# A change to a kernel

A Trainium2 kernel in raw Bass for eight cores. Each change is traced through the code before it is run; then its result is given, and at the end why.

## The inputs

From the reference program:

~~~python
kernel_name = 'mk_seq_preln_d1_jaxref_1024_4da2b6'
~~~

The reference program's inputs, by name, type and shape, before any split over the cores:

~~~text
L0_attn_hidden_states: float32 [8, 2048, 1024]
L0_attn_Wq: float32 [1024, 1024]
L0_attn_bq: float32 [1024]
L0_attn_Wk: float32 [1024, 1024]
L0_attn_bk: float32 [1024]
L0_attn_Wv: float32 [1024, 1024]
L0_attn_bv: float32 [1024]
L0_attn_Wo: float32 [1024, 1024]
L0_attn_bo: float32 [1024]
L0_ffn_wqkv: float32 [2, 1024, 1536]
L0_ffn_q_scale: float32 [2, 64]
L0_ffn_k_scale: float32 [2, 64]
L0_ffn_wo: float32 [2, 512, 1024]
L0_ffn_ln_g: float32 [2, 1024]
L0_ffn_ln_b: float32 [2, 1024]
L0_ffn_w1: float32 [2, 1024, 5460]
L0_ffn_b1: float32 [2, 5460]
L0_ffn_w2: float32 [2, 2730, 1024]
L0_ffn_b2: float32 [2, 1024]
~~~

## The kernel

This version passes the check below. Parts that the changes do not touch are left out, as marked.

~~~python
import contextlib
import numpy as np
import ml_dtypes
import concourse.bass as bass
import concourse.mybir as mybir
from concourse.bass_utils import run_bass_kernel_spmd
F32 = mybir.dt.float32
BF16 = mybir.dt.bfloat16
AF = mybir.ActivationFunctionType
ALU = mybir.AluOpType
AX = mybir.AxisListType
BF = ml_dtypes.bfloat16
N = 2048
DM = 1024
NT = 16
# ... lines 16 to 42 left out
def _inner_xpos_tables():
# ... lines 44 to 50 left out
    scale = base[None, :] ** power[:, None]
    scale = np.concatenate([scale, scale], -1)
    return (np.cos(freqs) * scale, np.sin(freqs) * scale,
            np.cos(freqs) / scale, np.sin(freqs) / scale)
# ... lines 55 to 65 left out
def host_constants():
# ... lines 67 to 76 left out
    c["mats"] = np.concatenate([np.eye(128), _two_heads(R_O.T), _two_heads(_rot_half_mat().T),
                                _two_heads(np.ones((64, 64))), np.full((128, 128), 1.0 / DM)],
# ... lines 79 to 134 left out
    def up(self, *key, by=1):
        self.count += by
        self.table[key] = self.count
        return self.handle, by
    def at(self, *key):
        return self.handle, self.table[key] if self.known else 1
# ... lines 141 to 149 left out
FIRST_UNIT = (0, 3, 8, 13)
LAST_UNIT = (2, 7, 12, 17)
def build_program(values, known):
# ... lines 153 to 172 left out
    stack = contextlib.ExitStack()
    def SB(name, shape, dt, where=stack):
        return where.enter_context(nc.sbuf_tensor(name, shape, dt)).ap()
    def PSUM(name, shape, dt):
        return stack.enter_context(nc.psum_tensor(name, shape, dt)).ap()
    def sem(name):
        return Sem(stack.enter_context(nc.semaphore(name)), values.setdefault(name, {}), known)
    def ring(name, n):
        return [sem(f"{name}{i}") for i in range(n)]
    with stack:
        SC = [PSUM("SC0", [128, 1024], F32), PSUM("SC1", [128, 1024], F32)]
        CX = PSUM("CX", [128, 1024], F32)
        FL = PSUM("FL", [128, 1024], F32)
        BANK = [t[:, h * 512:(h + 1) * 512] for t in (SC[0], SC[1], CX, FL) for h in range(2)]
        mats = SB("mats", [128, 640], BF16); matsf = SB("matsf", [128, 256], F32)
        idb, R_OT, R_IT, hsum, mean = [mats[:, i * 128:(i + 1) * 128] for i in range(5)]
        idf, swap = matsf[:, 0:128], matsf[:, 128:256]
        par = SB("params", [128, 160], F32)
        bq_sb, bk_sb = par[:, 0:8], par[:, 8:16]
        layers = lambda a, n: par[:, a:a + 2 * n].rearrange("p (l n) -> p l n", l=2)
# ... lines 193 to 198 stand in the diff
        nmean = SB("nmean", [128, 2], F32); nmr = SB("nmr", [128, 2], F32); lnv = SB("lnv", [128, 2], F32); rstd = SB("rstd", [128, 2], F32)
        qmax = SB("qmax", [128, 8], F32); qk2 = SB("qk2", [128, 2], F32)
        pmax = SB("pmax", [128, 4], F32); negB = SB("negB", [128, 2], F32)
        smax = SB("smax", [128, 4], F32); negBi = SB("negBi", [128, 2], F32)
        outer = contextlib.ExitStack()
        va = SB("va", [128, NT, 8, 3, 64], BF16, outer)
        qT = [SB(f"qT{i}", [128, N], BF16, outer) for i in range(2)]
        kT = [SB(f"kT{i}", [128, N], BF16, outer) for i in range(2)]
        SB("pad0", [128, 64], BF16, outer)
        hT = SB("hT", [128, DC, N], BF16, outer)
        SB("pad1", [128, 32], BF16, outer)
        cosO = SB("cosO", [128, N], BF16, outer); sinO = SB("sinO", [128, N], BF16, outer)
        qraw = [SB(f"qraw{i}", [128, 512], BF16, outer) for i in range(2)]
        sq = [SB(f"sq{i}", [128, 512], BF16, outer) for i in range(2)]
        t1 = [SB(f"t1_{i}", [128, 512], F32, outer) for i in range(2)]
        fourth = contextlib.ExitStack()
        xt3 = SB("xt3", [128, 1024], F32, fourth)
        fourth.close()
        t2 = [SB(f"t2_{i}", [128, 512], F32, outer) for i in range(2)]
        b_rep = SB("b_rep", [128, 1024], F32, outer)
        first = contextlib.ExitStack()
        wqk0 = SB("wqk0", [128, 2, 1024], BF16, first)
        first.close()
        E = [SB(f"E{i}", [128, 1024], BF16, outer) for i in range(4)]
# ... lines 223 to 228 stand in the diff
        SB("pad2", [128, 1024], BF16, outer)
        qks = SB("qks", [128, 256], F32, outer); qka = SB("qka", [128, 256], F32, outer)
        tiles = contextlib.ExitStack()
        xt = [SB(f"xt{i}", [128, 1024], F32, tiles) for i in range(3)]
        tiles.close()
        wqk = [SB(f"wqk{i + 1}", [128, 2, 1024], BF16, outer) for i in range(3)]
        outer.close()
        inner = contextlib.ExitStack()
        xfT = SB("xfT", [128, DC, 2052], F32, inner)
        xb = SB("xb", [128, DC, 2052], BF16, inner)
        tab = contextlib.ExitStack()
        cq8 = SB("cq8", [128, N], BF16, tab); sq8 = SB("sq8", [128, N], BF16, tab)
        ckb = SB("ckb", [128, N], BF16, tab); skb = SB("skb", [128, N], BF16, tab)
        tab.close()
# ... lines 243 to 245 left out
        att = contextlib.ExitStack()
        CAi = SB("CAi", [128, 512], F32, att); CBi = SB("CBi", [128, 512], F32, att)
        rdi = SB("rdi", [128, 512], F32, att)
        qri = [SB(f"qri{i}", [128, 512], BF16, att) for i in range(2)]
        wvi_st = contextlib.ExitStack()
        wvi = SB("wvi", [128, DC, 512], BF16, wvi_st)
        wvi_st.close()
        Ei = [SB(f"Ei{i}", [128, 2, 512], BF16, att) for i in range(4)]
        att.close()
        fin = contextlib.ExitStack()
        xr = [SB(f"xr{i}", [128, 1024], F32, fin) for i in range(4)]
        fin.close()
        hn = SB("hn", [128, DC, 1024], BF16, inner)
        vst = contextlib.ExitStack()
        last = contextlib.ExitStack()
# ... lines 261 to 264 left out
        last.close()
        vi = SB("vi", [128, 4, NT, 3, 64], BF16, vst)
        cxi = SB("cxi", [128, 4, N], BF16, vst)
        more = contextlib.ExitStack()
        w1 += [SB(f"w1_{i}", [128, 1024], BF16, more) for i in (5, 6)]
        more.close()
        qi1 = SB("qi1", [128, N], BF16, vst)
        wst = contextlib.ExitStack()
        qi0 = SB("qi0", [128, N], BF16, wst); ki0 = SB("ki0", [128, N], BF16, wst)
        wst.close()
        woi = SB("woi", [128, 4, 1024], BF16, vst)
        more = contextlib.ExitStack()
        w1 += [SB("w1_7", [128, 1024], BF16, more)]
        more.close()
# ... lines 279 to 281 left out
        vst.close()
# ... lines 283 to 286 left out
        rot_st = contextlib.ExitStack()
# ... lines 288 to 291 left out
        rot_st.close()
# ... lines 293 to 295 left out
        inner.close()
# ... lines 297 to 300 left out
        cst = sem("const_loaded"); idl = sem("idb_loaded"); ini = sem("memset_done"); vones = sem("va_ones")
        x_ld = ring("x_loaded", 8)
        bst = sem("row_stats"); rlv = sem("row_lnvar"); rrs = sem("row_rstd"); h_rdy = sem("h_ready")
        h_tp = sem("h_transposed"); hT_ev = sem("hT_evicted")
        wv_ld = ring("wv_loaded", 8); v_mm = sem("v_mm"); v_ev = sem("v_evicted")
        bvr = sem("bv_loaded")
# ... lines 307 to 310 left out
        def sp_ln1(e):
# ... lines 312 to 319 left out
            e.dma_start(b_rep, dw["bv_rep"]).then_inc(*bvr.up("bv", by=16))
# ... lines 321 to 327 left out
            e.dma_start(matsf, dconst["matsf"]).then_inc(*cst.up("matsf", by=16))
            e.dma_start(qks, dw["qks_rep"]).then_inc(*cst.up("all", by=16))
            for t in range(8, NT):
                sp_x_tile(e, t)
        V_ORDER = ([(t, 0) for t in range(4)] + [(t, 1) for t in range(4)]
                   + [(t, h) for t in range(4, NT) for h in range(2)])
        V_STEP = {th: n for n, th in enumerate(V_ORDER)}
        def dve_row_stats(e, ph, t, src):
            if t >= 2:
                e.wait_ge(*h_rdy.at(t - 2) if ph == 0 else h0_rdy.at(t - 2))
            for i in range(2):
                e.bn_stats(bns[:, t % 2, i * 6:(i + 1) * 6],
# ... lines 340 to 357 stand in the diff
            for t in range(NT + 5):
                if t < NT:
                    e.wait_ge(*x_ld[t % 8].at(t))
                    dve_row_stats(e, 0, t, XS[t % 8])
                s, r = divmod(t - 6, 4)
                for j in (2 * s, 2 * s + 1):
                    if r == 0 and 0 <= s < 4:
                        dve_qk_raw(e, 0, j)
                    elif r == 1 and 0 <= s < 4:
                        dve_qk_sin(e, 0, j)
                    elif r == 2 and 0 <= s < 4:
                        dve_qk_max(e, 0, j)
                if 5 <= t < NT + 5:
                    if t == 5:
                        e.wait_ge(*bvr.at("bv"))
                    dve_v_evict(e, 2 * t - 10)
                    dve_v_evict(e, 2 * t - 9)
            dve_bound(e, 0)
        def dve_v_evict(e, n):
            t, h = V_ORDER[n]
            e.wait_ge(*v_mm.at(n))
            pairs = lambda a: a.rearrange("p (a d) -> p a d", a=8)
            e.tensor_tensor(va[:, t, :, 2 * h, :], pairs(BANK[n % 4]), pairs(b_rep[:, h * 512:(h + 1) * 512]),
                            ALU.add).then_inc(*v_ev.up(n))
        def act_ln1(e):
            e.wait_ge(*ini.at("ln125"))
            e.activation(lnv[:, 0:1], eps5, AF.Ln).then_inc(*rlv.up("tables"))
# ... lines 385 to 397 stand in the diff
                                 scale=rstd[:, i:i + 1]).then_inc(*h_rdy.up(t))
                if t >= 1:
                    e.wait_ge(*h_tp.at(t - 1))
                    e.copy(hT[:, :, (t - 1) * 128:t * 128],
                           TP1[(t - 1) % 2].rearrange("p (c n) -> p c n", c=DC)).then_inc(*hT_ev.up(t - 1))
            act_bound(e, 0)
        TP1 = [BANK[4].bitcast(BF16), BANK[5].bitcast(BF16)]
        def pool_ln1(e):
            for h in range(2):
                for c in range(0, DC, 2):
                    e.dma_start(wvo[:, c:c + 2, h * 512:(h + 1) * 512],
                                dw["wv_r"][c:c + 2, :, h * 512:(h + 1) * 512].rearrange("c p n -> p c n")
# ... lines 410 to 421 left out
            vones.up("ones", by=0)
            for c in range(DC):
                if c == 0:
                    e.wait_ge(*v_mm.at(2 * NT - 1))
# ... lines 426 to 437 left out
        def pe_ln1(e):
            e.wait_ge(*idl.at("idb"))
            for t in range(NT + 4):
# ... lines 441 to 444 left out
                if t < NT:
# ... lines 446 to 452 left out
                if 3 <= t < NT + 3:
# ... lines 454 to 463 left out
        qk_mm = sem("qk_mm"); qk_raw = sem("qk_raw"); qk_rot = sem("qk_rot"); qk_sin = sem("qk_sin")
        qk_sq = sem("qk_squared"); qk_nrm = sem("qk_norm"); qk_max = sem("qk_max"); qk_out = sem("qk_out")
        bd_q = sem("bound_qk"); bd_p = sem("bound_prod"); bd_sw = sem("bound_swap")
        bd_m = sem("bound_max"); bd_l = sem("bound_ln"); bd_e = sem("bound_exp"); bd_n = sem("bound_neg")
        wo_ld = sem("wo_loaded")
# ... lines 469 to 493 left out
        def dve_qk_raw(e, g, j):
# ... lines 495 to 499 left out
            e.tensor_scalar(qraw[i], FLB[i], b, None, ALU.add, ALU.bypass).then_inc(*qk_raw.up(g, j, 0))
# ... lines 501 to 504 left out
            e.scalar_tensor_tensor(t1[i], FLB[i], b, cosO[:, s * 512:(s + 1) * 512], ALU.add,
                                   ALU.mult).then_inc(*qk_raw.up(g, j, 1))
# ... lines 507 to 509 left out
        def dve_qk_sin(e, g, j):
            s, i = divmod(j, 2)
            e.wait_ge(*qk_rot.at(g, j))
            e.tensor_tensor(t2[i], FLB[i], sinO[:, s * 512:(s + 1) * 512],
                            ALU.mult).then_inc(*qk_sin.up(g, j))
        def pool_qk_square(e, g, j):
# ... lines 516 to 521 left out
            e.tensor_tensor(sq[i], qraw[i], qraw[i], ALU.mult).then_inc(*qk_sq.up(g, j))
        def pool_qk_sum(e, g, j):
# ... lines 524 to 527 left out
            e.tensor_tensor((qT, kT)[i][g % 2][:, s * 512:(s + 1) * 512], t1[i], t2[i],
                            ALU.add).then_inc(*qk_out.up(g, j))
# ... lines 530 to 540 left out
        def dve_bound(e, g):
# ... lines 542 to 549 left out
            e.tensor_tensor(pmax[:, 0:1], qk2[:, 0:1], qk2[:, 1:2], ALU.mult).then_inc(*bd_p.up(g))
# ... lines 551 to 555 left out
            e.tensor_scalar(negB[:, g % 2:g % 2 + 1], pmax[:, 3:4], -1.0, None, ALU.mult,
                            ALU.bypass).then_inc(*bd_n.up(g))
# ... lines 558 to 560 left out
        def act_bound(e, g):
            e.wait_ge(*bd_m.at(g))
            e.activation(pmax[:, 2:3], pmax[:, 1:2], AF.Ln).then_inc(*bd_l.up(g))
            e.wait_ge(*bd_l.at(g))
            e.activation(pmax[:, 3:4], pmax[:, 2:3], AF.Exp, bias=ln125, scale=0.5).then_inc(*bd_e.up(g))
        sc_mm = sem("scores"); ex = sem("exp"); cx_mm = sem("ctx_mm"); cx_ev = sem("ctx_evicted")
        dn_a = sem("den_a_moved"); dn_b = sem("den_b_moved"); dn_r = sem("den_recip"); cx_out = sem("ctx_out")
        def pe_score(e, g, n):
            s, kc = divmod(n, 16)
# ... lines 570 to 573 left out
            for h in range(2):
                p = slice(64 * h, 64 * h + 64)
                m = e.matmul(SC[n % 2][:, h * 512:(h + 1) * 512], kT[g % 2][p, kc * 128:(kc + 1) * 128],
# ... lines 577 to 580 left out
        def pe_ctx(e, g, n):
            s, kc = divmod(n, 16)
            e.wait_ge(*ex.at(g, n))
            for h in range(2):
                if kc == 0 and (g or s):
                    e.wait_ge(*cx_ev.at(*((g, s - 1) if s else (g - 1, 3)), h))
                m = e.matmul(CX[:, h * 512:(h + 1) * 512], v_ones(va, kc, g, h),
                             E[n % 4][:, h * 512:(h + 1) * 512], start=kc == 0, stop=kc == 15)
            if kc == 15:
                m.then_inc(*cx_mm.up(g, s))
        def pe_outer(e):
            e.wait_ge(*v_ev.at(2 * NT - 1))
            e.wait_ge(*vones.at("ones"))
# ... lines 594 to 616 left out
        def act_exp(e, g, n):
# ... lines 618 to 620 left out
            e.activation(E[n % 4], SC[n % 2], AF.Exp, bias=negB[:, g % 2:g % 2 + 1],
                         scale=0.125).then_inc(*ex.up(g, n))
# ... lines 623 to 636 left out
        def dve_ctx_evict(e, g, s):
            e.wait_ge(*cx_mm.at(g, s))
            if g or s:
                e.wait_ge(*cx_out.at(*(g, s - 1, 1) if s else (g - 1, 3, 1)))
            e.tensor_copy(CA, CX[:, 0:512]).then_inc(*cx_ev.up(g, s, 0))
            e.tensor_copy(CB, CX[:, 512:1024]).then_inc(*cx_ev.up(g, s, 1))
        def dve_ctx_recip(e, g, s, part):
            e.wait_ge(*dn_a.at(g, s))
            e.wait_ge(*dn_b.at(g, s))
            c = slice(part * 128, (part + 1) * 128)
            e.reciprocal(rden[:, c], lden[:, c]).then_inc(*dn_r.up(g, s, part))
        def dve_ctx_scale(e, g, s):
            e.wait_ge(*dn_r.at(g, s, 3))
            for h, c in ((0, CA), (1, CB)):
                p = slice(64 * h, 64 * h + 64)
                e.tensor_tensor(ctxT[p, g, s * 512:(s + 1) * 512], c[p, :], rden[p, :],
                                ALU.mult).then_inc(*cx_out.up(g, s, h))
# ... lines 654 to 683 left out
        bor = sem("bo_loaded"); xbo = sem("x_plus_bo"); wo_mm = sem("wo_mm"); x1 = sem("x1_sum")
        x1_st = ring("x1_stored", 4); xo_ld = ring("x_again", 4); h0_rdy = sem("h0_ready"); h0_tp = sem("h0_transposed")
        xf_ev = sem("xf_evicted"); xb_rdy = sem("xb_ready"); col0 = sem("col0_zero")
        tab_ld = sem("tables_loaded")
        def sp_tables(e, l):
            for sb, nm in ((cq8, "cq8"), (sq8, "sq8"), (ckb, "ckb"), (skb, "skb")):
                e.dma_start(sb, dconst[nm]).then_inc(*tab_ld.up(l, by=16))
        XT = xt + [xt3]
        def sp_x_again(e, t):
            if t >= 4:
                e.wait_ge(*x1_st[t % 4].at(t - 4))
                e.wait_ge(*h0_rdy.at(t - 4))
            e.dma_start(XT[t % 4], x_d[t * 128:(t + 1) * 128, :]).then_inc(*xo_ld[t % 4].up(t, by=16))
        def sp_oproj(e):
            e.wait_ge(*v_ev.at(2 * NT - 1))
            e.dma_start(b_rep, dw["bo_rep"]).then_inc(*bor.up("bo", by=16))
            for g in range(DC):
# ... lines 701 to 717 stand in the diff
            pool_wvi(e, 0)
# ... lines 719 to 729 stand in the diff
                    e.tensor_copy(xb[:, :, n:n + 128], xfT[:, :, n:n + 128]).then_inc(*xb_rdy.up(t - 3))
        def pe_oproj(e):
            for t in range(NT + 2):
                if t < NT:
                    for h in range(2):
                        if t >= 2:
                            e.wait_ge(*x1.at(t - 2, h))
                        if t % 4 == 0 and h == 0:
                            e.wait_ge(*cx_out.at(7, t // 4, 1))
                        for c in range(DC):
                            if t == 0 and h == 0:
                                e.wait_ge(*wo_ld.at(DC - 1))
                            m = e.matmul(SC[t % 2][:, h * 512:(h + 1) * 512], ctxT[:, c, t * 128:(t + 1) * 128],
                                         wvo[:, c, h * 512:(h + 1) * 512], start=c == 0, stop=c == 7)
                        m.then_inc(*wo_mm.up(t, h))
                if t >= 2:
                    e.wait_ge(*h0_rdy.at(t - 2))
                    if t >= 4:
                        e.wait_ge(*xf_ev.at(t - 4, 1))
                    elif t == 2:
# ... lines 750 to 779 stand in the diff
                        n = 1 + (t - 2) * 128
                        e.copy(xfT[:, 4 * i:4 * i + 4, n:n + 128],
                               (CX, FL)[t % 2][:, i * 512:(i + 1) * 512].rearrange(
                                   "p (c n) -> p c n", c=4)).then_inc(*xf_ev.up(t - 2, i))
# ... lines 784 to 790 stand in the diff
        nbi = sem("inner_bound")
        def dve_inner_bound(e):
            e.wait_ge(*cst.at("all"))
            e.tensor_scalar(qka, qks, -1.0, None, ALU.mult, ALU.bypass).then_inc(*nbi.up("neg"))
            e.wait_ge(*nbi.at("neg"))
            e.tensor_tensor(qka, qka, qks, ALU.max).then_inc(*nbi.up("abs"))
            e.wait_ge(*nbi.at("abs"))
            e.tensor_reduce(smax, qka.rearrange("p (a d) -> p a d", a=4), AX.X,
                            ALU.max).then_inc(*nbi.up("max"))
            e.wait_ge(*nbi.at("max"))
            e.scalar_tensor_tensor(negBi, smax[:, 0:4:2], -8.0, smax[:, 1:4:2], ALU.mult,
                                   ALU.mult).then_inc(*nbi.up("all"))
        def pool_wvi(e, l):
            for c in range(DC):
                e.dma_start(wvi[:, c, :], dw["wv_i"][l, c]).then_inc(*wvi_ld.up(l, by=16))
        def pool_wqi(e, l, h):
            p, i = divmod(h, 2)
            if h >= 3:
                e.wait_ge(*qi_mm.at(l, (h - 3) // 2, 6 + (h - 3) % 2))
            slot = (8 * l + h) % 3
            e.dma_start(wqi[slot], dw["wqkv_qk"][l, 4 * i + p]).then_inc(*wqi_ld[slot].up(l, h, by=16))
        def pool_woi(e, l):
# ... lines 813 to 824 stand in the diff
                    e.wait_ge(*x1.at(NT - 1, 1))
                e.wait_ge(*xb_rdy.at(t))
            elif t == 0:
                e.wait_ge(*w2_xb.at(l - 1, 0, 7, 1))
            elif t == 8:
                e.wait_ge(*w2_xb.at(l - 1, 1, 7, 1))
            if t >= 4:
                e.wait_ge(*(vi_evA, vi_evB)[t % 2].at(l, t - 4))
            for c in range(DC):
                if t == 0 and c == 0:
                    e.wait_ge(*wvi_ld.at(l))
                m = e.matmul(BANK[t % 4], XB(c, t * 128, 128), wvi[:, c, :], start=c == 0, stop=c == 7)
            m.then_inc(*vi_mm.up(l, t))
        def vi_parts(t):
            return vi[:, :, t, 0:3:2, :], BANK[t % 4].rearrange("p (h a d) -> p a h d", h=2, a=4)
# ... lines 840 to 847 left out
        def pe_qi_proj(e, l, p, j, c0, c1):
            s, i = divmod(j, 2)
            before = prev_pair(l, p, j)
            if c0 == 0:
                if j < 2:
                    e.wait_ge(*wqi_ld[(8 * l + j % 2 + 2 * p) % 3].at(l, 2 * p + i))
                    if p == 0:
                        e.wait_ge(*(w2_add.at(l - 1, 1, 7, 1) if l else xf_ev.at(NT - 1, 1)))
# ... lines 856 to 869 left out
        def dve_qi_raw(e, l, p, j):
# ... lines 871 to 877 left out
            e.scalar_tensor_tensor(u1[i], FLB[i], (qs_sb, ks_sb)[i][:, l:l + 1],
                                   (cq8, ckb)[i][:, s * 512:(s + 1) * 512], ALU.mult,
                                   ALU.mult).then_inc(*qi_raw.up(l, p, j))
# ... lines 881 to 883 left out
        def dve_qi_sin(e, l, p, j):
# ... lines 885 to 889 left out
            e.scalar_tensor_tensor(u2[i], FLB[i], (qsr_sb, ksr_sb)[i][:, l:l + 1],
                                   (sq8, skb)[i][:, s * 512:(s + 1) * 512], ALU.mult,
                                   ALU.mult).then_inc(*qi_sin.up(l, p, j))
        def pool_qi_square(e, l, p, j):
# ... lines 894 to 897 left out
            e.tensor_tensor(sqi[j % 2], qri[j % 2], qri[j % 2], ALU.mult).then_inc(*qi_sq.up(l, p, j))
# ... lines 899 to 902 left out
        def act_qi_rnorm(e, l, p, j):
# ... lines 904 to 907 left out
            e.activation(rn[j % 2], FLB[j % 2], AF.Ln, bias=eps18).then_inc(*qi_ln.up(l, p, j))
            e.wait_ge(*qi_ln.at(l, p, j))
            e.activation(rn[j % 2], rn[j % 2], AF.Exp, scale=-0.5).then_inc(*qi_rn.up(l, p, j))
        def pool_qi_sum(e, l, p, j):
            e.wait_ge(*qi_sin.at(l, p, j))
            e.tensor_tensor(u1[j % 2], u1[j % 2], u2[j % 2], ALU.add).then_inc(*qi_sum.up(l, p, j))
        def dve_qi_out(e, l, p, j):
# ... lines 915 to 919 left out
            e.tensor_tensor((qi, ki)[i][p % 2][:, s * 512:(s + 1) * 512], u1[i], rn[i],
                            ALU.mult).then_inc(*qi_out.up(l, p, j))
# ... lines 922 to 961 left out
        si_mm = sem("inner_scores"); ei = sem("inner_exp"); msk = sem("inner_masked")
        ci_mm = sem("inner_ctx_mm"); ci_ev = sem("inner_ctx_evicted"); di_l = sem("inner_den_ln")
        di_r = sem("inner_den_recip"); ci_out = sem("inner_ctx_out")
        wi_mm = sem("inner_wo_mm"); wi_add = sem("inner_wo_added"); wi_xb = sem("inner_wo_xb")
        wi_xa = sem("inner_wo_xb_act")
        def unit(M):
            p, m = divmod(M, 18)
            s, u = SLICE_UNITS[m]
            parts = [(4 * (s - (w == "prev")) + c, q0, n, col, w)
                     for w, c, q0, n, col in (UNITS if s else UNITS0)[u]]
            width = max(col + n for _, _, n, col, _ in parts)
            return p, m, s, parts, width
        def exps(M):
            return (El if M >= 54 else Ei)[M % 4]
        def ctx_bufs(p):
            return (CAl, CBl, rdl) if p == 3 else (CAi, CBi, rdi)
        def pe_iscore(e, l, M):
            p, m, s, parts, width = unit(M)
            if M >= 2:
                e.wait_ge(*ei.at(l, M - 2))
            else:
                e.wait_ge(*vi_evA.at(l, NT - 2))
                e.wait_ge(*vi_evB.at(l, NT - 1))
            if m in FIRST_UNIT:
                e.wait_ge(*qi_out.at(l, p, 2 * s + 1))
            for kc, q0, n, col, w in parts:
                for h in range(2):
                    r = slice(64 * h, 64 * h + 64)
                    q = s * 512 + q0
                    i = e.matmul(SC[M % 2][:, h * 512 + col:h * 512 + col + n],
                                 ki[p % 2][r, kc * 128:(kc + 1) * 128], qi[p % 2][r, q:q + n],
                                 start=True, stop=True)
            i.then_inc(*si_mm.up(l, M))
        def act_iexp(e, l, M):
            p, m, s, parts, width = unit(M)
# ... lines 997 to 999 left out
            src = SC[M % 2].rearrange("p (h n) -> p h n", h=2)
            e.activation(exps(M)[:, :, 0:width], src[:, :, 0:width], AF.Exp,
                         bias=negBi[:, l:l + 1]).then_inc(*ei.up(l, M))
        def pool_mask(e, l, M):
            p, m, s, parts, width = unit(M)
            e.wait_ge(*ei.at(l, M))
            E4 = exps(M).rearrange("p h (b n) -> p h b n", b=4)
            blocks = [(w, col // 128 if w == "same" else (col + n) // 128 - 1)
                      for _, _, n, col, w in parts]
            for k, (w, b) in enumerate(blocks):
                sign = 1 if w == "same" else -1
                e.affine_select(E4[:, :, b, :], E4[:, :, b, :], [[0, 2], [sign, 128]], ALU.is_ge, 0.0,
                                base=0, channel_multiplier=-sign).then_inc(*msk.up(l, M, k))
            msk.up(l, M, by=0)
        def pe_ictx(e, l, M):
            p, m, s, parts, width = unit(M)
# ... lines 1016 to 1029 stand in the diff
            e.wait_ge(*ci_mm.at(l, p, s))
            before = (l, p, s - 1) if s else (l, p - 1, 3) if p else None
            if before:
                e.wait_ge(*ci_out.at(*before, 1))
                e.wait_ge(*di_r.at(*before))
            CAi, CBi, _ = ctx_bufs(p)
            e.tensor_copy(CAi, CX[:, 0:512]).then_inc(*ci_ev.up(l, p, s, 0))
            e.tensor_copy(CBi, CX[:, 512:1024]).then_inc(*ci_ev.up(l, p, s))
        def act_irecip(e, l, p, s):
            before = (l, p, s - 1) if s else (l, p - 1, 3) if p else None
# ... lines 1040 to 1058 stand in the diff
        SUM_UNITS = {54 + 13: 0, 54 + 14: 1}
        def pe_iwo(e, l, s, c):
            if c == 0:
                e.wait_ge(*ci_out.at(l, 3, s, 1))
            if s == 0 and c == 0:
                e.wait_ge(*woi_ld.at(l))
            if s == 1 and c < 2:
                e.wait_ge(*(ln_mu, ln_vr)[c].at(l, 0))
            elif s or c >= 2:
                e.wait_ge(*wi_add.at(*(l, s, c - 2) if c >= 2 else (l, s - 1, c + 6)))
            for p in range(4):
                m = e.matmul(FLB[c % 2], woi[:, p, c * 128:(c + 1) * 128],
                             cxi[:, p, s * 512:(s + 1) * 512], start=p == 0, stop=p == 3)
            m.then_inc(*wi_mm.up(l, s, c))
        def dve_iwo_add(e, l, s, c):
            e.wait_ge(*wi_mm.at(l, s, c))
            x = xfT[:, c, 1 + s * 512:1 + (s + 1) * 512]
            e.tensor_tensor(x, FLB[c % 2], x, ALU.add).then_inc(*wi_add.up(l, s, c))
        def pool_iwo_cast(e, l, s, c):
            e.wait_ge(*wi_add.at(l, s, c))
            sl = slice(1 + s * 512, 1 + (s + 1) * 512)
            e.tensor_copy(xb[:, c, sl], xfT[:, c, sl]).then_inc(*wi_xb.up(l, s, c))
# ... lines 1081 to 1102 left out
                if M >= 3:
                    pe_ictx(e, l, M - 3)
        def dve_iattn(e, l):
            for M in range(72):
                p, m = divmod(M, 18)
                i, odd = divmod(m, 2)
                if p < 3 and not odd and i >= 1:
                    dve_qi_raw(e, l, p + 1, i - 1)
                if p < 3 and odd and i >= 1:
                    dve_qi_sin(e, l, p + 1, i - 1)
                if p < 3 and not odd and i >= 2:
                    dve_qi_out(e, l, p + 1, i - 2)
                if p >= 1 and m == 0:
                    dve_qi_out(e, l, p, 7)
# ... lines 1117 to 1130 stand in the diff
                if M >= 54 + 16:
                    dve_ln_center(e, l, 0, M - 54 - 16)
                    dve_ln_scale(e, l, 0, M - 54 - 16)
        def act_iattn(e, l):
            for M in range(72):
                p, m = divmod(M, 18)
                i, odd = divmod(m, 2)
                act_iexp(e, l, M)
# ... lines 1139 to 1147 stand in the diff
                    act_square(e, l, 0, 2 * (M - 63) + 1)
                if M == 54 + 14:
                    act_ln_ms(e, l, 0)
                    act_ln_rstd(e, l, 0)
                if M == 54 + 16:
                    act_iwo_cast(e, l, 0)
                    act_iwo_cast(e, l, 1)
                if M == 54 + 17:
# ... lines 1156 to 1162 stand in the diff
                if p < 3 and not odd and i >= 1:
                    pool_qi_square(e, l, p + 1, i - 1)
                pool_mask(e, l, M)
                if p < 3 and odd and i >= 1:
                    pool_qi_sum(e, l, p + 1, i - 1)
                if p < 2 and m >= 16 and 2 * p + m - 11 < 8:
                    pool_wqi(e, l, 2 * p + m - 11)
                if p == 3 and m == 1:
                    pool_woi(e, l)
                if p == 3 and m == 3:
                    e.wait_ge(*qi_sin.at(l, 3, 7))
                    for k in range(5):
                        pool_w1(e, l, 0, k)
# ... lines 1176 to 1178 left out
        ln_x2 = sem("ln_squared"); ln_sm = sem("ln_sums"); ln_sx = sem("ln_sum_x"); ln_mu = sem("ln_mean"); ln_ms = sem("ln_mean_sq")
        ln_vr = sem("ln_var"); ln_ln = sem("ln_var_ln"); ln_rs = sem("ln_rstd")
        ln_xc = sem("ln_centered"); ln_xd = sem("ln_centered_dve"); ln_xm = sem("ln_scaled"); hn_rdy = sem("hn_ready")
# ... lines 1182 to 1188 left out
        def ln_bank(s):
            return FL if s in (0, 3) else CX
        def pe_ln_sums(e, l, s, part):
# ... lines 1192 to 1195 left out
            for c in range(DC):
                if part:
                    e.wait_ge(*ln_x2.at(l, s, c))
                m = e.matmul(ps, mean, x2[c] if part else XB(c, s * 512, 512), start=c == 0, stop=c == 7)
# ... lines 1200 to 1203 left out
        def dve_ln_var(e, l, s):
# ... lines 1205 to 1211 left out
            e.scalar_tensor_tensor(rs[s % 2], ps[:, 512:1024], 1e-5, rs[s % 2], ALU.add,
                                   ALU.subtract).then_inc(*ln_vr.up(l, s))
# ... lines 1214 to 1218 left out
        def act_ln_rstd(e, l, s):
            e.wait_ge(*ln_vr.at(l, s))
            e.activation(rs[s % 2], rs[s % 2], AF.Ln).then_inc(*ln_ln.up(l, s))
            e.wait_ge(*ln_ln.at(l, s))
            e.activation(rs[s % 2], rs[s % 2], AF.Exp, scale=-0.5).then_inc(*ln_rs.up(l, s))
# ... lines 1224 to 1234 left out
        def ln_center(e, l, ms, k):
# ... lines 1236 to 1243 left out
            return e.tensor_tensor(ln_xcb(ms, k), XF(c, s * 512, 512), mu[s % 2], ALU.subtract)
# ... lines 1245 to 1248 left out
        def dve_ln_scale(e, l, ms, k):
# ... lines 1250 to 1252 left out
            e.tensor_tensor(ln_xcb(ms, k), ln_xcb(ms, k), rs[s % 2], ALU.mult).then_inc(*ln_xm.up(l, s, c))
        def act_ln_out(e, l, ms, k):
# ... lines 1255 to 1258 left out
            e.activation(hn[:, c, (s % 2) * 512:(s % 2 + 1) * 512], ln_xcb(ms, k), AF.Identity,
                         bias=lnb_sb[:, l, c:c + 1], scale=lng_sb[:, l, c:c + 1]).then_inc(*hn_rdy.up(l, s, c))
# ... lines 1261 to 1273 left out
        def dve_iwo_rest(e, l):
            dve_ln_center(e, l, 0, 2)
            dve_ln_scale(e, l, 0, 2)
            dve_ictx_evict(e, l, 3, 3)
# ... lines 1278 to 1283 left out
            dve_ictx_scale(e, l, 3, 3)
# ... lines 1285 to 1330 left out
        w1_ld = ring("w1_loaded", 5); f_a = sem("ffn_a"); f_g = sem("ffn_g"); f_gl = sem("ffn_gelu")
        f_h = sem("ffn_h"); w2_ld = ring("w2_loaded", 5); w2_mm = sem("ffn_out"); w2_add = sem("ffn_added")
        w2_xb = sem("ffn_xb"); w2_hd = sem("ffn_w2_half"); h2_z = sem("h2_zero")
# ... lines 1334 to 1352 left out
        def pool_w2(e, l, ms, k):
            slot = ((2 * l + ms) * 16 + k) % 5
            if k >= 5:
                e.wait_ge(*(w2_mm.at(l, ms, (k - 5) // 2) if k % 2 == 0 else w2_hd.at(l, ms, k - 5)))
            elif ms:
                e.wait_ge(*w2_mm.at(l, 0, 7))
# ... lines 1359 to 1364 left out
        def pe_ffn_unit(e, l, ms, n):
            u, hf = FFN_ORDER[ms][n]
            for i, f in ((0, f_a), (1, f_g))[:1 if u == NU - 1 else 2]:
                k = 2 * u + i
                ps = SC[i][:, n % 2 * 512:(n % 2 + 1) * 512]
# ... lines 1370 to 1381 left out
        def act_ffn_unit(e, l, ms, n):
            u, hf = FFN_ORDER[ms][n]
            b = slice(n % 2 * 512, (n % 2 + 1) * 512)
            if n >= 2:
                e.wait_ge(*f_h.at(l, ms, *FFN_ORDER[ms][n - 2]))
            if u < NU - 1:
                e.wait_ge(*f_g.at(l, ms, u, hf))
                e.activation(gg[n % 2], SC[1][:, b], AF.Gelu,
                             bias=b1g_sb[:, l, u:u + 1]).then_inc(*f_gl.up(l, ms, u, hf))
            else:
                e.wait_ge(*f_a.at(l, ms, u, hf))
                e.activation(gg[n % 2][0:64, :], SC[0][64:128, b], AF.Gelu,
                             bias=b1g_sb[64:128, l, u:u + 1]).then_inc(*f_gl.up(l, ms, u, hf))
        def dve_ffn_unit(e, l, ms, n):
            u, hf = FFN_ORDER[ms][n]
            b = slice(n % 2 * 512, (n % 2 + 1) * 512)
            e.wait_ge(*f_gl.at(l, ms, u, hf))
            e.wait_ge(*f_a.at(l, ms, u, hf))
            r = slice(0, 64 if u == NU - 1 else 128)
            if u == NU - 1:
                e.wait_ge(*h2_z.at(l))
            e.scalar_tensor_tensor(h2[r, u, hf * 512:(hf + 1) * 512], SC[0][r, b], b1a_sb[r, l, u:u + 1],
                                   gg[n % 2][r, :], ALU.add, ALU.mult).then_inc(*f_h.up(l, ms, u, hf))
# ... lines 1405 to 1440 left out
        def w2_bank(gq, hf):
            return (CX, FL)[gq % 2][:, hf * 512:(hf + 1) * 512]
        def pe_ffn_out(e, l, ms):
            for gq in range(DC):
# ... lines 1445 to 1450 left out
                for hb in range(2):
# ... lines 1452 to 1454 left out
                    for hf in range(2):
# ... lines 1456 to 1461 left out
                        if hb == 1:
                            m.then_inc(*w2_mm.up(l, ms, gq, hf))
                        elif hf == 1:
                            m.then_inc(*w2_hd.up(l, ms, k))
                w2_mm.up(l, ms, gq, by=0)
        def dve_ffn_out(e, l, ms):
            for gq in range(DC):
                for hf in range(2):
                    e.wait_ge(*w2_mm.at(l, ms, gq, hf))
                    n = 1 + ms * 1024 + hf * 512
                    x = xfT[:, gq, n:n + 512]
                    e.scalar_tensor_tensor(x, w2_bank(gq, hf), b2_sb[:, l, gq:gq + 1], x, ALU.add,
                                           ALU.add).then_inc(*w2_add.up(l, ms, gq, hf))
# ... lines 1475 to 1482 left out
        def pool_ffn_out(e, l, ms):
# ... lines 1484 to 1504 left out
            elif l == 0:
                e.wait_ge(*w2_mm.at(0, 1, 7))
                for h in range(3):
                    pool_wqi(e, 1, h)
        xr_ld = ring("x1_reloaded", 4); f_tp = sem("out_transposed"); f_o = sem("out_added")
        o_st = ring("out_stored", 4)
        def sp_final(e):
            e.wait_ge(*f_a.at(1, 1, NU - 1, 1))
            for t in range(NT + 2):
                if t < NT:
# ... lines 1515 to 1521 left out
            for t in range(NT - 4, NT):
                e.wait_ge(*o_st[t % 4].at(t))
        def pe_final(e):
            for t in range(NT):
# ... lines 1526 to 1530 left out
                for c in range(DC):
                    m = e.transpose(SC[t % 2][:, c * 128:(c + 1) * 128],
                                    xfT[:, c, 1 + t * 128:1 + (t + 1) * 128], idf)
                m.then_inc(*f_tp.up(t))
        def dve_final(e):
            for t in range(NT):
                e.wait_ge(*xr_ld[t % 4].at(t))
                e.wait_ge(*f_tp.at(t))
                for h in range(2):
                    sl = slice(h * 512, (h + 1) * 512)
                    e.tensor_tensor(xr[t % 4][:, sl], SC[t % 2][:, sl], xr[t % 4][:, sl],
                                    ALU.add).then_inc(*f_o.up(t, h))
        with nc.Block() as block:
            @block.tensor
            def _(e):
# ... lines 1546 to 1557 left out
            def _(e):
# ... lines 1559 to 1571 left out
            def _(e):
# ... lines 1573 to 1583 left out
            def _(e):
# ... lines 1585 to 1595 left out
            def _(e):
# ... lines 1597 to 1625 left out
~~~

## The check

Each version is built for the chip and then run in the instruction-level simulator with its race detector on. The run must end, and the outputs must be finite and agree with the reference within bounds. A version can fail by a data race, a semaphore race, a deadlock, NaN or inf, wrong values, a read of memory that it has not written, or a refusal by the build. The simulator fills memory that was never written with NaN and refuses most reads of bytes that still belong to an earlier tile.

## Change 1, to the kernel above

~~~diff
--- before.py
+++ after.py
@@ -193,6 +193,7 @@
         b1a_sb, b1g_sb, b2_sb = layers(16, NU), layers(60, NU), layers(104, 8)
         lng_sb, lnb_sb = layers(120, 8), layers(136, 8)
         qs_sb, qsr_sb, ks_sb, ksr_sb = [par[:, a:a + 2] for a in (152, 154, 156, 158)]
+        ones = SB("ones", [128, 64], BF16)
         eps5 = SB("eps5", [128, 1], F32); eps18 = SB("eps18", [128, 1], F32)
         ln125 = SB("ln125", [128, 1], F32)
         bns = SB("bns", [128, 2, 12], F32); bnm = SB("bnm", [128, 2, 2], F32)
@@ -223,6 +224,9 @@
         ctxT = SB("ctxT", [128, DC, N], BF16, outer)
         wvo = SB("wvo", [128, DC, 1024], BF16, outer)
         h0 = SB("h0", [128, 1024], F32, outer)
+        fourth = contextlib.ExitStack()
+        h0s = [h0, SB("h0b", [128, 1024], F32, fourth)]
+        fourth.close()
         CA = SB("CA", [128, 512], F32, outer); CB = SB("CB", [128, 512], F32, outer)
         lden = SB("lden", [128, 512], F32, outer); rden = SB("rden", [128, 512], F32, outer)
         h1 = [h0.bitcast(BF16)[:, i * 1024:(i + 1) * 1024] for i in range(2)]
@@ -340,18 +344,23 @@
                            src[:, i * 512:(i + 1) * 512]).then_inc(*bst.up(ph, t, i))
             e.wait_ge(*bst.at(ph, t, 1))
             e.bn_aggr(bnm[:, t % 2, :], bns[:, t % 2, :]).then_inc(*bst.up(ph, t))
-            if ph == 0:
-                e.wait_ge(*bst.at(ph, t))
-                e.tensor_scalar(nmean[:, t % 2:t % 2 + 1], bnm[:, t % 2, 0:1], -1.0, None, ALU.mult,
-                                ALU.bypass).then_inc(*bst.up(ph, t, "neg"))
+            e.wait_ge(*bst.at(ph, t))
+            e.tensor_scalar(nmean[:, t % 2:t % 2 + 1], bnm[:, t % 2, 0:1], -1.0, None, ALU.mult,
+                            ALU.bypass).then_inc(*bst.up(ph, t, "neg"))
         def act_row_rstd(e, ph, t):
             e.wait_ge(*bst.at(ph, t))
             e.activation(lnv[:, t % 2:t % 2 + 1], bnm[:, t % 2, 1:2], AF.Ln,
                          bias=eps5).then_inc(*rlv.up(ph, t))
             e.wait_ge(*rlv.at(ph, t))
-            e.activation(rstd[:, t % 2:t % 2 + 1], lnv[:, t % 2:t % 2 + 1], AF.Exp,
-                         scale=-0.5).then_inc(*rrs.up(ph, t))
+            i = t % 2
+            e.activation(rstd[:, i:i + 1], lnv[:, i:i + 1], AF.Exp, scale=-0.5).then_inc(*rrs.up(ph, t))
+            e.wait_ge(*bst.at(ph, t, "neg"))
+            e.wait_ge(*rrs.at(ph, t))
+            e.activation(nmr[:, i:i + 1], rstd[:, i:i + 1], AF.Identity,
+                         scale=nmean[:, i:i + 1]).then_inc(*rrs.up(ph, t, "mean"))
+            e.wait_ge(*rrs.at(ph, t, "mean"))
         def dve_ln1(e):
+            e.memset(ones, 1.0).then_inc(*ini.up("ones"))
             e.memset(eps5, 1e-5).then_inc(*ini.up("eps5"))
             e.memset(eps18, 1e-18).then_inc(*ini.up("eps18"))
             e.memset(ln125, float(np.log(0.125))).then_inc(*ini.up("ln125"))
@@ -385,13 +394,8 @@
             e.wait_ge(*rlv.at("tables"))
             for t in range(NT + 1):
                 if t < NT:
+                    i = t % 2
                     act_row_rstd(e, 0, t)
-                    i = t % 2
-                    e.wait_ge(*bst.at(0, t, "neg"))
-                    e.wait_ge(*rrs.at(0, t))
-                    e.activation(nmr[:, i:i + 1], rstd[:, i:i + 1], AF.Identity,
-                                 scale=nmean[:, i:i + 1]).then_inc(*rrs.up(0, t, "mean"))
-                    e.wait_ge(*rrs.at(0, t, "mean"))
                     if t >= 2:
                         e.wait_ge(*h_tp.at(t - 2))
                     e.activation(h1[i], XS[t % 8], AF.Identity, bias=nmr[:, i:i + 1],
@@ -701,17 +705,23 @@
                 for s in range(4):
                     sp_den(e, g, s)
                     if g == 7 and s == 0:
-                        for t in range(3):
-                            sp_x_again(e, t)
                         e.wait_ge(*qk_out.at(7, 7))
                         e.wait_ge(*qk_nrm.at(7, 7))
+                        for t in range(4):
+                            sp_x_again(e, t)
                         sp_tables(e, 0)
             for t in range(NT):
-                if t + 3 < NT:
+                if 4 <= t + 3 < NT:
                     sp_x_again(e, t + 3)
                 e.wait_ge(*x1.at(t, 1))
                 e.dma_start(x1s_d[t * 128:(t + 1) * 128, :], XT[t % 4]).then_inc(*x1_st[t % 4].up(t, by=16))
+        def pool_x_bo(e, t):
+            e.wait_ge(*xo_ld[t % 4].at(t))
+            e.tensor_tensor(XT[t % 4], XT[t % 4], b_rep, ALU.add).then_inc(*xbo.up(t))
         def pool_oproj(e):
+            e.wait_ge(*bor.at("bo"))
+            for t in range(4):
+                pool_x_bo(e, t)
             e.wait_ge(*cx_mm.at(7, 3))
             e.memset(xfT[:, :, 0:1], 0.0).then_inc(*col0.up("xf"))
             e.memset(xb[:, :, 0:1], 0.0).then_inc(*col0.up("xb"))
@@ -719,11 +729,9 @@
             e.wait_ge(*cx_out.at(7, 3, 1))
             for h in range(3):
                 pool_wqi(e, 0, h)
-            e.wait_ge(*bor.at("bo"))
-            for t in range(NT + 3):
-                if t < NT:
-                    e.wait_ge(*xo_ld[t % 4].at(t))
-                    e.tensor_tensor(XT[t % 4], XT[t % 4], b_rep, ALU.add).then_inc(*xbo.up(t))
+            for t in range(1, NT + 3):
+                if 4 <= t < NT:
+                    pool_x_bo(e, t)
                 if t >= 3:
                     e.wait_ge(*xf_ev.at(t - 3, 1))
                     n = 1 + (t - 3) * 128
@@ -750,30 +758,29 @@
                         e.wait_ge(*cx_ev.at(7, 3, 1))
                     for c in range(DC):
                         m = e.transpose((CX, FL)[t % 2][:, c * 128:(c + 1) * 128],
-                                        h0[:, c * 128:(c + 1) * 128], idf)
+                                        h0s[t % 2][:, c * 128:(c + 1) * 128], idf)
                     m.then_inc(*h0_tp.up(t - 2))
         def dve_oproj(e):
-            for t in range(NT + 1):
-                if t < NT:
-                    e.wait_ge(*xbo.at(t))
-                    for h in range(2):
-                        e.wait_ge(*wo_mm.at(t, h))
-                        sl = slice(h * 512, (h + 1) * 512)
-                        e.tensor_tensor(XT[t % 4][:, sl], SC[t % 2][:, sl], XT[t % 4][:, sl],
-                                        ALU.add).then_inc(*x1.up(t, h))
-                    e.wait_ge(*x1.at(t, 1))
-                    dve_row_stats(e, 1, t, XT[t % 4])
-                if t >= 1:
-                    e.wait_ge(*rrs.at(1, t - 1))
-                    if t >= 2:
-                        e.wait_ge(*h0_tp.at(t - 2))
-                    e.tensor_scalar(h0, XT[(t - 1) % 4], bnm[:, (t - 1) % 2, 0:1],
-                                    rstd[:, (t - 1) % 2:(t - 1) % 2 + 1], ALU.subtract,
-                                    ALU.mult).then_inc(*h0_rdy.up(t - 1))
+            for t in range(NT):
+                e.wait_ge(*xbo.at(t))
+                for h in range(2):
+                    e.wait_ge(*wo_mm.at(t, h))
+                    sl = slice(h * 512, (h + 1) * 512)
+                    e.tensor_tensor(XT[t % 4][:, sl], SC[t % 2][:, sl], XT[t % 4][:, sl],
+                                    ALU.add).then_inc(*x1.up(t, h))
+                e.wait_ge(*x1.at(t, 1))
+                dve_row_stats(e, 1, t, XT[t % 4])
         def act_oproj(e):
             for t in range(NT + 2):
                 if t < NT:
+                    i = t % 2
                     act_row_rstd(e, 1, t)
+                    if t == 1:
+                        e.wait_ge(*cx_out.at(7, 3, 1))
+                    if t >= 2:
+                        e.wait_ge(*h0_tp.at(t - 2))
+                    e.activation(h0s[i], XT[t % 4], AF.Identity, bias=nmr[:, i:i + 1],
+                                 scale=rstd[:, i:i + 1]).then_inc(*h0_rdy.up(t))
                 if t >= 2:
                     e.wait_ge(*h0_tp.at(t - 2))
                     for i in range(2):
@@ -784,7 +791,6 @@
         wvi_ld = sem("wvi_loaded"); wqi_ld = ring("wqi_loaded", 3)
         woi_ld = sem("woi_loaded")
         vi_mm = sem("vi_mm"); vi_evA = sem("vi_evicted_a"); vi_evB = sem("vi_evicted_b")
-        vi_one = sem("vi_ones")
         qi_mm = sem("qi_mm"); qi_raw = sem("qi_raw"); qi_rot = sem("qi_rot"); qi_sin = sem("qi_sin")
         qi_sq = sem("qi_squared"); qi_nrm = sem("qi_norm"); qi_ln = sem("qi_norm_ln")
         qi_rn = sem("qi_rnorm"); qi_sum = sem("qi_sum"); qi_out = sem("qi_out")
@@ -813,12 +819,6 @@
             e.wait_ge(*si_mm.at(l, 53))
             for p in range(4):
                 e.dma_start(woi[:, p, :], dw["wo_i"][l, p]).then_inc(*woi_ld.up(l, by=16))
-        def pool_vi_ones(e, l):
-            if l == 0:
-                e.wait_ge(*wo_mm.at(NT - 1, 1))
-            else:
-                e.wait_ge(*w2_mm.at(l - 1, 1, 7))
-            e.memset(vi[:, :, :, 1, :], 1.0).then_inc(*vi_one.up(l))
         def pe_vi(e, l, t):
             if l == 0:
                 if t == 0:
@@ -1016,14 +1016,14 @@
             e.wait_ge(*msk.at(l, M))
             if m == FIRST_UNIT[s] and (p or s):
                 e.wait_ge(*ci_ev.at(*(l, p, s - 1) if s else (l, p - 1, 3)))
-            if M == 0:
-                e.wait_ge(*vi_one.at(l))
             for k, (kc, q0, n, col, w) in enumerate(parts):
+                first, final = m == FIRST_UNIT[s], m == LAST_UNIT[s] and k == len(parts) - 1
                 for h in range(2):
-                    i = e.matmul(CX[:, h * 512 + q0:h * 512 + q0 + n], vi[:, p, kc, h:h + 2, :].rearrange("p a d -> p (a d)"),
-                                 exps(M)[:, h, col:col + n],
-                                 start=m == FIRST_UNIT[s],
-                                 stop=m == LAST_UNIT[s] and k == len(parts) - 1)
+                    e.matmul(CX[64 * h:64 * h + 64, q0:q0 + n], vi[:, p, kc, 2 * h, :],
+                             exps(M)[:, h, col:col + n], start=first, stop=final)
+                for h in range(2):
+                    i = e.matmul(CX[64 * h:64 * h + 64, 512 + q0:512 + q0 + n], ones,
+                                 exps(M)[:, h, col:col + n], start=first, stop=final)
             if m == LAST_UNIT[s]:
                 i.then_inc(*ci_mm.up(l, p, s))
         def dve_ictx_evict(e, l, p, s):
@@ -1040,19 +1040,16 @@
             e.wait_ge(*ci_ev.at(l, p, s))
             if before:
                 e.wait_ge(*ci_out.at(*before, 1))
-            CAi, CBi, rdi = ctx_bufs(p)
-            e.activation(rdi[0:64, :], CAi[64:128, :], AF.Ln).then_inc(*di_l.up(l, p, s, 0))
-            e.activation(rdi[64:128, :], CBi[0:64, :], AF.Ln).then_inc(*di_l.up(l, p, s, 1))
-            e.wait_ge(*di_l.at(l, p, s, 1))
+            _, CBi, rdi = ctx_bufs(p)
+            e.activation(rdi, CBi, AF.Ln).then_inc(*di_l.up(l, p, s))
+            e.wait_ge(*di_l.at(l, p, s))
             e.activation(rdi, rdi, AF.Exp, scale=-1.0).then_inc(*di_r.up(l, p, s))
         def dve_ictx_scale(e, l, p, s):
             e.wait_ge(*di_r.at(l, p, s))
             e.wait_ge(*ci_ev.at(l, p, s))
-            CAi, CBi, rdi = ctx_bufs(p)
-            for h, c in ((0, CAi), (1, CBi)):
-                r = slice(64 * h, 64 * h + 64)
-                e.tensor_tensor(cxi[r, p, s * 512:(s + 1) * 512], c[r, :], rdi[r, :],
-                                ALU.mult).then_inc(*ci_out.up(l, p, s, h))
+            CAi, _, rdi = ctx_bufs(p)
+            e.tensor_tensor(cxi[:, p, s * 512:(s + 1) * 512], CAi, rdi, ALU.mult).then_inc(*ci_out.up(l, p, s, 1))
+        EVICT = (5, 11, 15, 3)
         WO_UNITS = {54 + 8 + i: [(0, 2 * i), (0, 2 * i + 1)] for i in range(4)}
         WO_UNITS.update({54 + 15: [(1, 0), (1, 1)], 54 + 16: [(1, 2), (1, 3), (1, 4)],
                          54 + 17: [(1, 5), (1, 6), (1, 7)]})
@@ -1117,14 +1114,13 @@
                 for s, c in WO_UNITS.get(M, ()):
                     dve_iwo_add(e, l, s, c)
                 for s in range(3):
-                    if m == LAST_UNIT[s] + 3:
+                    if m == EVICT[s]:
                         dve_ictx_evict(e, l, p, s)
-                    if m == LAST_UNIT[s] + 5 or m == 17 and s == 2:
-                        if m <= 17 and (m == LAST_UNIT[s] + 5):
-                            dve_ictx_scale(e, l, p, s)
-                if p >= 1 and m == 2:
+                    if m == EVICT[s] + 2:
+                        dve_ictx_scale(e, l, p, s)
+                if p >= 1 and m == EVICT[3]:
                     dve_ictx_evict(e, l, p - 1, 3)
-                if p >= 1 and m == 4:
+                if p >= 1 and m == EVICT[3] + 2:
                     dve_ictx_scale(e, l, p - 1, 3)
                 if M == 54 + 14:
                     dve_ln_var(e, l, 0)
@@ -1139,9 +1135,9 @@
                 if p < 3 and odd and i >= 1:
                     act_qi_rnorm(e, l, p + 1, i - 1)
                 for s in range(3):
-                    if m == LAST_UNIT[s] + 4:
+                    if m == EVICT[s] + 1:
                         act_irecip(e, l, p, s)
-                if p >= 1 and m == 3:
+                if p >= 1 and m == EVICT[3] + 1:
                     act_irecip(e, l, p - 1, 3)
                 if 54 + 9 <= M < 54 + 13:
                     act_square(e, l, 0, 2 * (M - 63))
@@ -1156,7 +1152,6 @@
                     act_iwo_cast(e, l, 2)
                     act_ln_out(e, l, 0, 0)
         def pool_iattn(e, l):
-            pool_vi_ones(e, l)
             for M in range(72):
                 p, m = divmod(M, 18)
                 i, odd = divmod(m, 2)
~~~

### Trace

**Step 1. Hunks in order.**
- `ones`: new SBUF tile [128,64] BF16, 128 bytes per partition.
- `h0b`: new 4096-byte tile opened and closed before `CA`, `CB`, so it shares their bytes; `h0s = [h0, h0b]`.
- `dve_row_stats`: `nmean` is now written in both phases. `act_row_rstd` absorbs the `nmr` activation and its `bst`/`rrs` waits.
- `act_ln1`: the moved lines leave.
- SP: `sp_x_again` for t=0..3 now stands right after the `qk_out`/`qk_nrm` waits (t=0..2 stood before them).
- Pool: `pool_x_bo` is new; tiles 0..3 come first, the loop starts at 1.
- `pe_oproj` transposes `h0s[t % 2]`; `h0_rdy` moves from DVE to ACT.
- `vi_one` and `pool_vi_ones` leave.
- `pe_ictx`: context goes to CX bank 0, denominators to CX bank 1, each head in its own 64 partitions.
- `act_irecip`, `dve_ictx_scale`: full 128 partitions; `di_l` and `ci_out` are incremented once per slice.
- `EVICT = (5, 11, 15, 3)` replaces the offsets from `LAST_UNIT` in `dve_iattn` and `act_iattn`.

**Step 2. Space and `ones`.** The outer region sums to 209,088 bytes, ending after `wqk`. `mats`, `matsf` and `params` add 2,944. The small tiles add 244 bytes exactly, or 544 if each is rounded to 32. `ones` adds 128. The total is 212,404, or 212,704 rounded, against 212,992 (208 KiB, which the Trainium skill gives as approximate). Several inner allocations are left out, so that region cannot be summed. `ones` is written by `e.memset(ones, 1.0)` at the head of `dve_ln1`. Its first reader is `pe_ictx`, behind `msk`, which hangs on score matmuls that need DVE's `qi_out`; DVE's many later increments stand between.

**Step 3. Does `h0b` collide with `CA`/`CB`?** ACT writes it first at t=1, after `e.wait_ge(*cx_out.at(7, 3, 1))`. That increment follows the last reads of `CA` and `CB` on DVE. At t=3, `h0_tp.at(1)` protects the rewrite. PE reads `h0s[t % 2]` for tile t-2, and the parity agrees. Most of the inner tiles over these bytes stand in left-out lines.

**Step 4. The row statistics and x tiles.** DVE at t=2 waits `h0_rdy(0)`, which ACT gives after reading `bnm`, `nmean` and XT[0]. `nmean` slot 0 is therefore free. XT[0] is refilled for t=4 only after `x1_st(0)` and `h0_rdy(0)`. `xt3` covers exactly the two `t2` tiles (4096 bytes); its load now follows `qk_out.at(7, 7)`, the last read of `t2`.

**Step 5. Does the o-projection stall?** PE trip 2 needs `x1(0)`, then `h0_rdy(0)`. ACT trip 2 needs statistics of tile 2 (from `wo_mm(2)`, issued before the transposes of trip 2) and `h0_tp(0)`. PE trip 4 needs `xf_ev(0,1)`, given in ACT trip 2. Pool trip 4 runs `pool_x_bo(4)` before waiting `xf_ev(1,1)`, which ACT gives in trip 3. The last transpose is PE trip 17, ACT trip 17, Pool copy trip 18. No cycle shows.

**Step 6. The new context matmuls.** Output partitions 0-63 or 64-127 pair with a 64-column stationary operand. The skill's PSUM page makes `first_mm` clear a bank × the quadrants written. Heads 0 and 1 occupy different quadrants, and context and denominator different banks, so neither clears the other. `vi[:, p, kc, 2 * h, :]` reads columns 0 and 2, the ones named by `vi_parts`; column 1 is no longer read, so the lost memset leaves no unwritten read. CAi holds both contexts and CBi both denominators, so the full-width product is the right one. The last `ones` matmul carries `ci_mm`, and MATMULs complete in program order.

**Step 7. Waits removed with `pool_vi_ones`.** Pool loses `wo_mm(15,1)` and `w2_mm(l-1,1,7)`; PE loses `vi_one`. Pool's next work in `pool_iattn` is `pool_mask`, which waits `ei(l,M)`, or `pool_qi_square`, whose waits are left out. The evictions into `vi` follow `vi_mm`, and for l=0 `pe_vi` follows all `wo_mm` on PE.

**Step 8. Eviction at m=11 against PE.** Slice 2 begins at unit 8, whose `pe_ictx` stands at PE trip 11, as the last statement of that trip. It waits `ci_ev(l,p,1)`, now issued in DVE trip 11. Before it, DVE runs `dve_qi_sin(p+1, 4)`, waiting on `qi_rot`. Whether PE issues that rotation by trip 11 lies in left-out lines, so no verdict is drawn here.

**Step 9. Order inside one DVE trip.** With `EVICT`, the trips for p≥1 are:
- m=3: `dve_ictx_evict(l, p-1, 3)`.
- m=5, from `if m == EVICT[s]` with s=0: `dve_ictx_evict(l, p, 0)`.
- m=5 also, from `if p >= 1 and m == EVICT[3] + 2`: `dve_ictx_scale(l, p-1, 3)`.

Which comes first at m=5? The `for s in range(3)` loop is written first, so the eviction of slice 0 precedes the scaling of the previous pair's slice 3.

Does that eviction need the scaling? In `dve_ictx_evict`, with s=0 and p=1, `before = (l, p - 1, 3)`, and the function then runs `e.wait_ge(*ci_out.at(*before, 1))`. `ci_out` is raised only by `dve_ictx_scale`, with key `(l, p, s, 1)`. The producer stands behind the waiter on the same DVE queue.

**Step 10. Values at l=0, M=23 (p=1, m=5).** For p=0 the scalings ran at m=7, 13 and 17, giving `ci_out` = 1, 2, 3. Key (0,0,3,1) is the fourth increment, so the wait asks for 4. The instruction that would give 4 is issued after this wait. VectorE's queue is strict FIFO by the skill's PSUM page, and no other engine increments `ci_out`. DVE therefore stops at 3.

Did the removed code have the same order? Its slice-3 scaling was at m=4, before the eviction at m=5, so the wait was met. Moving `EVICT[3]` from 2 to 3 puts both in one trip in the wrong order.

**Step 11. Spread of the stall.** ACT's irecip of (0,1,0) at m=6 waits `ci_ev(0,1,0)`, which DVE never gives. PE trip 24 runs `pe_ictx(21)`, which is p=1, m=3, first unit of s=1, and waits `ci_ev(0,1,0)` as well. Nothing can release DVE.

**Step 12. Weighing.** The self-wait of DVE at M=23 is certain on every schedule and rests wholly on printed lines. The o-projection changes that run before it showed no earlier fault. The open order in step 8 would at most be another stall. The forecast is a deadlock in the first inner layer, at the eviction of pair 1, slice 0.

Verdict before the run: it deadlocks (chance of passing: 3 in 100).

### Result

The version deadlocked.

~~~text
DeadlockException: Deadlock detected!
simulate(): machine quiescent with 5 timeline(s) still parked — deadlock:
  Core 0: DVE waits for an instruction of its own.
  Core 0: DVE is stuck at I-15442 (EventSemaphore, just before kernel.py:1036): inner_ctx_out (Sem205) is 3 and must be >= 4. DVE I-15448 (TensorTensor, kernel.py:1051) would add 1, but comes 6 instructions after this wait, on the same engine; 28 more instructions would add to it.
  Core 0: PE is stuck at I-5794 (EventSemaphore, just before kernel.py:883): qi_raw (Sem188) is 36 and must be >= 38. DVE I-15452 (TensorCopy, kernel.py:877) would add 1, but comes 10 instructions after I-15442, where DVE is stuck; 91 more instructions would add to it.
  Core 0: SP is stuck at I-22829 (EventSemaphore, just before kernel.py:694): ffn_a (Sem227) is 0 and must be >= 88. PE I-6740 (Matmult, kernel.py:1374) would add 1, but comes 946 instructions after I-5794, where PE is stuck; 175 more instructions would add to it.
  Core 0: PL is stuck at I-21215 (EventSemaphore, just before kernel.py:898): qi_raw (Sem188) is 36 and must be >= 37. DVE I-15452 (TensorCopy, kernel.py:877) would add 1, but comes 10 instructions after I-15442, where DVE is stuck; 91 more instructions would add to it.
  Core 0: ACT is stuck at I-19053 (EventSemaphore, just before kernel.py:1044): inner_ctx_evicted (Sem202) is 8 and must be >= 10. DVE I-15444 (TensorCopy, kernel.py:1036) would add 1, but comes 2 instructions after I-15442, where DVE is stuck; 55 more instructions would add to it.
~~~

## Trying a fix

Steps 9 and 10 found this fault: DVE I-15442, stuck with inner_ctx_out at 3 and needing 4, is the slice-0 eviction at M=23. I-15448, six instructions later, is the scaling of (0,0,3). Step 11's PE wait is reached later; PE stops at qi_raw first.

~~~diff
--- before.py
+++ after.py
@@ -1114,4 +1114,8 @@
                 for s, c in WO_UNITS.get(M, ()):
                     dve_iwo_add(e, l, s, c)
+                if p >= 1 and m == EVICT[3]:
+                    dve_ictx_evict(e, l, p - 1, 3)
+                if p >= 1 and m == EVICT[3] + 2:
+                    dve_ictx_scale(e, l, p - 1, 3)
                 for s in range(3):
                     if m == EVICT[s]:
@@ -1119,8 +1123,4 @@
                     if m == EVICT[s] + 2:
                         dve_ictx_scale(e, l, p, s)
-                if p >= 1 and m == EVICT[3]:
-                    dve_ictx_evict(e, l, p - 1, 3)
-                if p >= 1 and m == EVICT[3] + 2:
-                    dve_ictx_scale(e, l, p - 1, 3)
                 if M == 54 + 14:
                     dve_ln_var(e, l, 0)
~~~

At m=5 the slice-3 scaling now precedes the eviction. Its di_r comes from ACT trip 4, fed by the eviction at m=3, so the chain closes. The other slots never meet in one trip. Counts and space stay unchanged. The stall lay at M=23, so pair 3, the second layer, buffers reused in left-out lines and the final values remain untested; they are the main risk. Chance of passing: 80 in 100.

The patched version passed the check.

The pass confirms that DVE no longer waits for its own later scaling, and that pair 3, the second layer and the final values met the check; the patched version was not run on a chip. The patch cures the fault by reordering two printed blocks. It keeps `EVICT` and every wait, and gives up no part of the change. The printed slots show no other shared trip to mend. No hunk of the change was tested alone.

## Why change 1 failed

The deciding rule comes from the code and the Trainium skill's PSUM page: VectorE's queue is strict FIFO, so a wait cannot be met by an instruction behind it. Before change 1 the slice-3 scaling stood at m=4 and the slice-0 eviction at m=5, so the written order of the two blocks did not matter. A chip would hang too (not run).

The trace in hindsight. Steps 9 and 10 decided it. Step 11 is right for ACT. It is false for PE, which it says "waits `ci_ev(0,1,0)` as well": PE stopped earlier, at `qi_raw`, and never reached that `pe_ictx`. The root is unaffected.

Step 8 rested on left-out lines and stayed open; the patched version keeps `EVICT` and passes, so the simulator found no stall there. The unseen inner tiles of steps 2 and 3 raised no refusal in that run. The byte sums of step 2 recount correctly.

To carry over. When evict and scale steps are moved between trips of an unrolled schedule, list the calls on each in-order engine in written order, above all those that now share a trip. Check that every increment that a wait needs from its own engine stands before that wait, in the same trip or an earlier one.
